# A change to a kernel

A Trainium2 kernel in Tile for eight cores. Each change is traced through the code before it is run; then its result is given, and at the end why.

## The inputs

From the reference program:

~~~python
kernel_name = 'mk_flamingo_gated_d1_seqx_r8_923132'
~~~

The reference program's inputs, by name, type and shape, before any split over the cores:

~~~text
x: bfloat16 [32, 64, 512]
ctx_4096: bfloat16 [32, 64, 512]
mask_1x1xSxS2_ff0: bfloat16 [1, 1, 64, 64]
g_xattn: bfloat16 [1]
g_ffn: bfloat16 [1]
L0_xattn_Wq: bfloat16 [4096, 512]
L0_xattn_Wk: bfloat16 [1024, 512]
L0_xattn_Wv: bfloat16 [1024, 512]
L0_xattn_Wo: bfloat16 [512, 4096]
L0_xattn_q_norm_w: bfloat16 [128]
L0_xattn_k_norm_w: bfloat16 [128]
L0_ffn_gate_w: bfloat16 [16, 512]
L0_ffn_w_gate_up: bfloat16 [16, 256, 512]
L0_ffn_w_down: bfloat16 [16, 512, 128]
L0_ffn_shared_w_gate_up: bfloat16 [1024, 512]
L0_ffn_shared_w_down: bfloat16 [512, 512]
~~~

## The kernel

This version passes the check below.

~~~python
from concourse import mybir
from concourse.masks import make_identity
import concourse.bass as bass
from concourse.libnrt import ArmIdentity
from concourse.kernels.custom_comms.operand import get_peer_info
BF = mybir.dt.bfloat16
F32 = mybir.dt.float32
FH = mybir.dt.float16
ALU = mybir.AluOpType
ACT = mybir.ActivationFunctionType
AX = mybir.AxisListType
PSUM = bass.MemoryType.PSUM
def input_shard_spec():
    C = ("core_a", "core_b", "hbm")
    return {
        "x": (C, None, None),
        "ctx_4096": (C, None, None),
        "L0_xattn_Wq": (C, None),
        "L0_xattn_Wv": (C, None),
        "L0_xattn_Wo": (None, C),
        "L0_ffn_w_gate_up": (C, None, None),
        "L0_ffn_w_down": (C, None, None),
        "L0_ffn_shared_w_gate_up": (C, None),
        "L0_ffn_shared_w_down": (C, None),
    }
def kernel(tc, ins, outs):
    nc = tc.nc
    out = outs[0]
    x, ctx = ins["x"], ins["ctx_4096"]
    Wq, Wk, Wv, Wo = (ins["L0_xattn_" + n] for n in ("Wq", "Wk", "Wv", "Wo"))
    GU, DN = ins["L0_ffn_w_gate_up"], ins["L0_ffn_w_down"]
    SGU, SD, GW = ins["L0_ffn_shared_w_gate_up"], ins["L0_ffn_shared_w_down"], ins["L0_ffn_gate_w"]
    mask = ins["mask_1x1xSxS2_ff0"]
    groups = [list(range(8))]
    NG = 8
    with (
        tc.sbuf_pool(name="per", bufs=1) as per,
        tc.sbuf_pool(name="wk", bufs=2) as wk,
        tc.tile_pool(name="psA", bufs=2, space=PSUM) as psA,
        tc.tile_pool(name="psB", bufs=1, space=PSUM) as psB,
    ):
        early_cm = tc.sbuf_pool(name="early", bufs=1)
        early = early_cm.__enter__()
        ctx_n = early.tile([128, 2, 512], BF, name="ctx_n")
        x_n = per.tile([128, 2, 512], BF, name="x_n")
        wq_n = early.tile([128, 4, 512], BF, name="wq_n")
        wk_n = early.tile([128, 8, 512], BF, name="wk_n")
        wv_n = early.tile([128, 512], BF, name="wv_n")
        wo_n = early.tile([128, 4, 512], BF, name="wo_n")
        gu_n = early.tile([128, 4, 512], BF, name="gu_n")
        dn_n = early.tile([128, 2, 4, 128], BF, name="dn_n")
        sgu_n = early.tile([128, 512], BF, name="sgu_n")
        sd_n = early.tile([64, 512], BF, name="sd_n")
        gw_n = early.tile([16, 512], BF, name="gw_n")
        maskt = per.tile([128, 64], BF, name="maskt")
        nw = per.tile([128, 2], BF, name="nw")
        gts = per.tile([128, 2], BF, name="gts")
        ctx_r = ctx[:, :, :].rearrange("(t b) s d -> (b s) t d", b=2)
        x_r = x[:, :, :].rearrange("(t b) s d -> (b s) t d", b=2)
        wk_r = Wk[:, :].rearrange("(a p) f -> p a f", p=128)
        nc.sync.dma_start(out=wq_n[:], in_=Wq[:, :].rearrange("(a p) f -> p a f", p=128))
        nc.scalar.dma_start(out=x_n[:], in_=x_r)
        nc.sync.dma_start(out=ctx_n[:], in_=ctx_r)
        nc.sync.dma_start(out=wk_n[:, 0:4, :], in_=wk_r[:, 0:4, :])
        with nc.allow_non_contiguous_dma(reason="tiny"):
            nc.sync.dma_start(out=nw[:, 0:1], in_=ins["L0_xattn_q_norm_w"][:].unsqueeze(1))
            nc.sync.dma_start(out=nw[:, 1:2], in_=ins["L0_xattn_k_norm_w"][:].unsqueeze(1))
        ET = mybir.EngineType
        order_cm = tc.manual_schedule(engines={ET.PE, ET.Activation, ET.DVE, ET.Pool})
        order_cm.__enter__()
        ident = per.tile([128, 128], BF, name="ident")
        make_identity(nc, ident[:])
        ones1 = per.tile([128, 1], BF, name="ones1")
        nc.vector.memset(ones1[:], 1.0)
        mhalf = per.tile([128, 8], F32, name="mhalf")
        nc.vector.memset(mhalf[:], -0.5)
        identh = per.tile([128, 128], FH, name="identh")
        nc.vector.tensor_copy(out=identh[:], in_=ident[:])
        iota = per.tile([128, 16], F32, name="iota")
        nc.gpsimd.iota(iota[:], [[1, 16]], base=0, channel_multiplier=0, allow_small_or_imprecise_dtypes=True)
        ptz = [per.tile([128, 2, 4, 128], FH, name=f"ptz{i}") for i in range(2)]
        rot = [0]
        inatt = []
        def big(shape, dt, name):
            if inatt:
                rot[0] = (rot[0] + 1) % 4 if inatt[0] else 2 + (rot[0] + 1) % 2
                if rot[0] < 2:
                    return psB.tile(shape, dt, name=name, tag=f"acc{rot[0]}")
                return psB.tile(shape, dt, name=name, tag="op", bufs=2)
            rot[0] = (rot[0] + 1) % 6
            if rot[0] < 2:
                return psA.tile(shape, dt, name=name, tag="big")
            if rot[0] < 4:
                return psB.tile(shape, dt, name=name, tag="op", bufs=2)
            return psB.tile(shape, dt, name=name, tag=("sp", "pt")[rot[0] - 4])
        def evac(out_ap, in_ap, eng):
            if eng == "v":
                return nc.vector.tensor_copy(out=out_ap, in_=in_ap)
            return nc.scalar.copy(out=out_ap, in_=in_ap)
        def tr4(dst, src, eng, dt=BF, rows=128):
            ps = big([128, 4, rows], dt, "ps_tr")
            for kb in range(4):
                nc.tensor.transpose(ps[:, kb, :], src[:, kb * 128:(kb + 1) * 128], (ident if dt == BF else identh)[0:rows, 0:rows])
            return evac(dst, ps[:], eng)
        def tr8(T, col, srcs, eng, dt=BF):
            ps = big([128, 2, 4, 128], dt, "ps_tr")
            for a in range(2):
                for kb in range(4):
                    nc.tensor.transpose(ps[:, a, kb, :], srcs[a][:, kb * 128:(kb + 1) * 128], (ident if dt == BF else identh)[:])
            return evac(T[:, :, col:col + 256].rearrange("p k (a f) -> p a k f", f=128), ps[:], eng)
        wq_t = [early.tile([128, 4, 256], BF, name=f"wq_t{h}") for h in range(2)]
        wo_t = [early.tile([128, 2, 512], BF, name=f"wo_t{h}") for h in range(2)]
        wv_t = early.tile([128, 4, 128], BF, name="wv_t")
        gu_t = per.tile([128, 4, 512], BF, name="gu_t")
        m_t = per.tile([128, 1792], BF, name="m_t")
        wq_all = [per.tile([128, 8, 4, 256], BF, name=f"wq_all{h}") for h in range(2)]
        wo_all = [per.tile([128, 8, 2, 512], BF, name=f"wo_all{h}") for h in range(2)]
        wkT = early.tile([128, 4, 1024], BF, name="wkT")
        wvT = early.tile([128, 8, 4, 128], BF, name="wvT")
        ctxT = early.tile([128, 4, 256], BF, name="ctxT")
        xT = per.tile([128, 4, 256], FH, name="xT")
        gT = per.tile([128, 4, 16], BF, name="gT")
        def gather(cc, dst, src, sem):
            return cc.remote_dma_broadcast_einops(dst, src, remote_sem=sem, repeat="R p f -> S p R f")
        def prep_wq(h):
            for a in range(2):
                g = tr4(wq_t[h][:, :, a * 128:(a + 1) * 128], wq_n[:, 2 * h + a, :], "vs"[a])
            return g
        def prep_wo(h):
            for j in range(2):
                ps = big([128, 4, 128], BF, "ps_wo")
                for a in range(4):
                    nc.tensor.transpose(ps[:, a, :], wo_n[:, a, (2 * h + j) * 128:(2 * h + j + 1) * 128], ident[:])
                g = evac(wo_t[h][:, j, :], ps[:].rearrange("p a f -> p (a f)"), "vs"[j])
            return g
        def after(load, dep):
            tc.add_manual_dep(load.ins, dep.ins.name, mybir.DependencyInfo(mybir.DependencyClass.Sync, mybir.DependencyReason.DATA), reason="dma queue order")
        cc_cm = tc.collective(replica_groups=groups, shared_outs=[wq_all[0][:], wq_all[1][:], wo_all[0][:], wo_all[1][:], wvT[:]], sems=5)
        cc = cc_cm.__enter__()
        def send(i, dst, src):
            inc = gather(cc, dst, src, cc.sems[i])
            cc.wait_inc(cc.sems[i], inc, acquire=[dst])
        def send_wq(h):
            send((0, 2)[h], wq_all[h][:].rearrange("p r k f -> p r (k f)"), wq_t[h][:].rearrange("p k f -> p (k f)"))
        def send_wo(h):
            send(3 + h, wo_all[h][:].rearrange("p r h f -> p r (h f)"), wo_t[h][:].rearrange("p h f -> p (h f)"))
        prep_wq(0)
        send_wq(0)
        for i in range(2):
            nc.gpsimd.memset(ptz[i][:], 0.0)
        def ln_stats(src):
            st = wk.tile([128, 6], F32, name="st")
            mv = wk.tile([128, 2], F32, name="mv")
            rs = wk.tile([128, 1], F32, name="rs")
            nc.vector.bn_stats(out=st[:], in_=src)
            nc.vector.bn_aggr(out=mv[:], in_=st[:])
            nc.vector.tensor_scalar(out=rs[:], in0=mv[:, 1:2], scalar1=1e-5, scalar2=None, op0=ALU.add)
            nc.gpsimd.tensor_tensor(out=rs[:], in0=rs[:], in1=mhalf[:, 0:1], op=ALU.pow)
            return mv, rs
        def ln_apply(src, dst, mvrs):
            mv, rs = mvrs
            return nc.vector.tensor_scalar(out=dst, in0=src, scalar1=mv[:, 0:1], scalar2=rs[:], op0=ALU.subtract, op1=ALU.mult)
        def ln_lo(src, hi_part, mvrs, lo):
            mv, rs = mvrs
            f = wk.tile([128, 512], F32, name="lnf")
            nb = wk.tile([128, 1], F32, name="nb")
            nc.vector.tensor_scalar(out=nb[:], in0=mv[:, 0:1], scalar1=rs[:], scalar2=-1.0, op0=ALU.mult, op1=ALU.mult)
            nc.scalar.activation(out=f[:], in_=src, func=ACT.Identity, scale=rs[:], bias=nb[:])
            nc.gpsimd.tensor_tensor(out=lo, in0=f[:], in1=hi_part, op=ALU.subtract)
        xh = per.tile([128, 2, 512], FH, name="xh")
        wqk = per.tile([128, 1], F32, name="wqk")
        kT = per.tile([128, 8, 256], FH, name="kT")
        v_sb = per.tile([128, 2, 1024], FH, name="v_sb")
        kh = early.tile([128, 2, 1024], FH, name="kh")
        ksq = early.tile([128, 512], F32, name="ksq")
        kss = early.tile([128, 2, 8], F32, name="kss")
        kps = {}
        def k_mm(half, t):
            hs = slice(half * 512, half * 512 + 512)
            kp = psB.tile([128, 512], F32, name="kp", tag=f"acc{t}")
            for kb in range(4):
                nc.tensor.matmul(kp[:], ctxT[:, kb, t * 128:(t + 1) * 128], wkT[:, kb, hs], start=kb == 0, stop=kb == 3)
            kps[half, t] = kp
        def k_sq2(half):
            for t in range(2):
                for g in range(4):
                    nc.scalar.activation(out=ksq[:, g * 128:(g + 1) * 128], in_=kps[half, t][:, g * 128:(g + 1) * 128], func=ACT.Square, accum_out=kss[:, t, half * 4 + g:half * 4 + g + 1])
            ks = kss[:, :, half * 4:half * 4 + 4]
            nc.vector.tensor_scalar(out=ks, in0=ks, scalar1=1.0 / 128, scalar2=1e-5, op0=ALU.mult, op1=ALU.add)
            nc.gpsimd.tensor_tensor(out=ks, in0=ks, in1=mhalf[:].rearrange("p (t g) -> p t g", t=2), op=ALU.pow)
        def k_sq(half, t):
            kp = kps[half, t]
            for g in range(4):
                nc.scalar.activation(out=ksq[:, g * 128:(g + 1) * 128], in_=kp[:, g * 128:(g + 1) * 128], func=ACT.Square, accum_out=kss[:, t, half * 4 + g:half * 4 + g + 1])
            gs = slice(half * 4, half * 4 + 4)
            nc.vector.tensor_scalar(out=kss[:, t, gs], in0=kss[:, t, gs], scalar1=1.0 / 128, scalar2=1e-5, op0=ALU.mult, op1=ALU.add)
            nc.gpsimd.tensor_tensor(out=kss[:, t, gs], in0=kss[:, t, gs], in1=mhalf[:, 0:4], op=ALU.pow)
        def k_norm(half, t):
            hs = slice(half * 512, half * 512 + 512)
            gs = slice(half * 4, half * 4 + 4)
            return nc.vector.tensor_tensor(
                out=kh[:, t, hs].rearrange("p (g f) -> p g f", f=128),
                in0=kps[half, t][:].rearrange("p (g f) -> p g f", f=128),
                in1=kss[:, t, gs].unsqueeze(2).broadcast_to([128, 4, 128]), op=ALU.mult)
        def k_tr(half, t, name="ps_k"):
            gs = slice(half * 4, half * 4 + 4)
            ps = big([128, 4, 128], FH, name)
            for g in range(4):
                nc.tensor.transpose(ps[:, g, :], kh[:, t, (half * 4 + g) * 128:(half * 4 + g + 1) * 128], identh[:])
            nc.vector.tensor_scalar(out=kT[:, gs, t * 128:(t + 1) * 128], in0=ps[:], scalar1=wqk[:], scalar2=None, op0=ALU.mult)
        mvrs = [ln_stats(x_n[:, t, :]) for t in range(2)]
        tr8(ctxT, 0, [ctx_n[:, 0, :], ctx_n[:, 1, :]], "s")
        prep_wq(1)
        gate = tr8(wkT, 0, [wk_n[:, 0, :], wk_n[:, 1, :]], "s")
        for t in range(2):
            ln_apply(x_n[:, t, :], xh[:, t, :], mvrs[t])
        tr8(wkT, 256, [wk_n[:, 2, :], wk_n[:, 3, :]], "v")
        mask2 = mask[:, :, :, :].rearrange("a b q k -> (a b q) k")
        with nc.allow_non_contiguous_dma(reason="tiny"):
            for d in (
                nc.sync.dma_start(out=wk_n[:, 4:8, :], in_=wk_r[:, 4:8, :]),
                nc.sync.dma_start(out=wv_n[:], in_=Wv[:, :]),
                nc.sync.dma_start(out=wo_n[:], in_=Wo[:, :].rearrange("(a p) f -> p a f", p=128)),
                nc.sync.dma_start(out=maskt[0:64, :], in_=mask2),
                nc.sync.dma_start(out=maskt[64:128, :], in_=mask2),
                nc.sync.dma_start(out=gts[:, 0:1], in_=ins["g_xattn"][:].unsqueeze(0).broadcast_to([128, 1])),
                nc.sync.dma_start(out=gts[:, 1:2], in_=ins["g_ffn"][:].unsqueeze(0).broadcast_to([128, 1])),
            ):
                after(d, gate)
        tr8(xT, 0, [xh[:, 0, :], xh[:, 1, :]], "v", dt=FH)
        k_mm(0, 0)
        k_mm(0, 1)
        k_sq2(0)
        k_norm(0, 0)
        k_norm(0, 1)
        nc.vector.tensor_tensor(out=wqk[:], in0=nw[:, 0:1], in1=nw[:, 1:2], op=ALU.mult)
        def warm(n):
            junk = psB.tile([128, 512], F32, name="junk", tag="sp")
            for _ in range(n):
                nc.tensor.matmul(junk[:], ctxT[:, 0, 0:128], ctxT[:, 0:2, :].rearrange("p k f -> p (k f)"), start=True, stop=True)
        warm(2)
        def late_loads(dep):
            for d in (
                nc.sync.dma_start(out=gu_n[:], in_=GU[:, :, :].rearrange("e (a p) f -> p (e a) f", p=128)),
                nc.sync.dma_start(out=dn_n[:], in_=DN[:, :, :].rearrange("e (a p) f -> p e a f", p=128)),
                nc.sync.dma_start(out=sgu_n[:], in_=SGU[:, :]),
                nc.sync.dma_start(out=sd_n[:], in_=SD[:, :]),
                nc.sync.dma_start(out=gw_n[:], in_=GW[:, :]),
            ):
                after(d, dep)
        def ffn_gu(a, eng):
            tr8(gu_t, a * 256, [gu_n[:, 2 * a, :], gu_n[:, 2 * a + 1, :]], eng)
        def ffn_dn(eng):
            ps = big([128, 8, 128], BF, "ps_dn")
            for e in range(2):
                for a in range(4):
                    nc.tensor.transpose(ps[:, e * 4 + a, :], dn_n[:, e, a, :], ident[:])
            evac(m_t[:, 768:1792].rearrange("p (a f) -> p a f", a=8), ps[:], eng)
        def v_proj(half, t, eng):
            hs = slice(half * 512, half * 512 + 512)
            vp = big([128, 512], F32, "vp")
            for kb in range(4):
                nc.tensor.matmul(vp[:].rearrange("p (r f) -> p r f", r=4), ctxT[:, kb, t * 128:(t + 1) * 128], wvT[:, half * 4:half * 4 + 4, kb, :], start=kb == 0, stop=kb == 3)
            evac(v_sb[:, t, hs], vp[:], eng)
        oT = per.tile([128, 32, 256], FH, name="oT")
        acc = {}
        st_ = [dict() for _ in range(NG)]
        def hi(i):
            return i // 4, 2 * (i % 4)
        def q_mm(i, hp):
            half, s0 = hi(i)
            qp = psA.tile([128, 2, 256], F32, name="qp", tag="big")
            for j in range(2):
                for kb in range(4):
                    nc.tensor.matmul(qp[:, j, :], wq_all[half][:, s0 + hp, kb, j * 128:(j + 1) * 128], xT[:, kb, :], start=kb == 0, stop=kb == 3)
            st_[i]["qp", hp] = qp
        def q_ev(i, hp):
            d = st_[i]
            if hp == 0:
                d["q"] = wk.tile([128, 4, 4, 64], FH, name="q_sb")
                d["q2"] = wk.tile([128, 4, 4, 64], BF, name="q2")
            qv = d["qp", hp][:].rearrange("p j (b s) -> p j b s", s=64)
            qo = d["q"][:, :, hp * 2:hp * 2 + 2, :].rearrange("p b j s -> p j b s")
            return (nc.vector.tensor_copy if hp else nc.scalar.copy)(out=qo, in_=qv)
        def q_sq(i, hp):
            d = st_[i]
            nc.scalar.activation(out=d["q2"][:, :, hp * 2:hp * 2 + 2, :], in_=d["q"][:, :, hp * 2:hp * 2 + 2, :], func=ACT.Square)
        def s_mm(i):
            d = st_[i]
            _, s0 = hi(i)
            d["ssq"] = ssq = psB.tile([128, 8], F32, name="ssq", tag="pt")
            d["sp"] = sp = psB.tile([128, 8, 64], F32, name="sp", tag="sp")
            for hp in range(2):
                for b in range(4):
                    n = hp * 4 + b
                    nc.tensor.matmul(ssq[:, n:n + 1], d["q2"][:, b, hp * 2:hp * 2 + 2, :].rearrange("p j s -> p (j s)"), ones1[:], start=True, stop=True)
            for hp in range(2):
                for b in range(4):
                    n = hp * 4 + b
                    nc.tensor.matmul(sp[:, n, :], d["q"][:, b, hp * 2:hp * 2 + 2, :].rearrange("p j s -> p (j s)"), kT[:, s0 + hp, b * 64:(b + 1) * 64], start=True, stop=True)
        def bsl(t):
            return slice(0, 4) if t is None else slice(2 * t, 2 * t + 2)
        def hb(ap):
            return ap.rearrange("p (h b) -> p h b", b=4)
        def hbk(ap):
            return ap.rearrange("p (h b) k -> p h b k", b=4)
        def c_tiles(i):
            d = st_[i]
            if "rq" not in d:
                d["rq"] = wk.tile([128, 8], F32, name="rq")
                d["t1"] = wk.tile([128, 8, 64], F32, name="t1")
                d["nm"] = wk.tile([128, 8], F32, name="nm")
                d["ex"] = wk.tile([128, 8, 64], FH, name="ex")
                d["sm"] = wk.tile([128, 8], F32, name="sm")
                d["pr"] = wk.tile([128, 8, 64], FH, name="pr")
            return d
        def c_rq(i, t=None):
            d = c_tiles(i)
            rq, bs = hb(d["rq"][:])[:, :, bsl(t)], bsl(t)
            nc.vector.tensor_scalar(out=rq, in0=hb(d["ssq"][:])[:, :, bs], scalar1=128e-5, scalar2=None, op0=ALU.add)
            nc.gpsimd.tensor_tensor(out=rq, in0=rq, in1=hb(mhalf[:])[:, :, bs], op=ALU.pow)
        def bc(ap, t):
            return hb(ap)[:, :, bsl(t)].unsqueeze(3).broadcast_to([128, 2, 4 if t is None else 2, 64])
        def c_t1(i, t=None):
            d = c_tiles(i)
            t1 = hbk(d["t1"][:])[:, :, bsl(t)]
            nc.vector.tensor_tensor(out=t1, in0=hbk(d["sp"][:])[:, :, bsl(t)], in1=bc(d["rq"][:], t), op=ALU.mult)
            nc.gpsimd.tensor_tensor(out=t1, in0=t1, in1=maskt[:].unsqueeze(1).unsqueeze(1).broadcast_to([128, 2, 4 if t is None else 2, 64]), op=ALU.add)
        def c_max(i, t=None):
            d = c_tiles(i)
            nc.vector.tensor_reduce(out=hb(d["nm"][:])[:, :, bsl(t)], in_=hbk(d["t1"][:])[:, :, bsl(t)], axis=AX.X, op=ALU.max)
        def c_sub(i, t=None):
            d = c_tiles(i)
            t1 = hbk(d["t1"][:])[:, :, bsl(t)]
            nc.gpsimd.tensor_tensor(out=t1, in0=t1, in1=bc(d["nm"][:], t), op=ALU.subtract)
        def c_exp(i, t=None):
            d = c_tiles(i)
            nc.scalar.activation(out=hbk(d["ex"][:])[:, :, bsl(t)], in_=hbk(d["t1"][:])[:, :, bsl(t)], func=ACT.Exp)
        def c_sum(i, t=None):
            d = c_tiles(i)
            sm = hb(d["sm"][:])[:, :, bsl(t)]
            nc.vector.tensor_reduce(out=sm, in_=hbk(d["ex"][:])[:, :, bsl(t)], axis=AX.X, op=ALU.add)
        def c_rcp(i):
            sm = st_[i]["sm"]
            nc.vector.reciprocal(out=sm[:], in_=sm[:])
        def c_prm(i, t=None):
            d = c_tiles(i)
            nc.vector.tensor_tensor(out=hbk(d["pr"][:])[:, :, bsl(t)], in0=hbk(d["ex"][:])[:, :, bsl(t)], in1=bc(d["sm"][:], t), op=ALU.mult)
        def pt_mm(i, t=None):
            d = st_[i]
            tl = range(2) if t is None else [t]
            pt = psB.tile([128, 2, 2, 128], FH, name="pt", tag="pt")
            for tt in tl:
                for hp in range(2):
                    nc.tensor.transpose(pt[:, tt, hp, :], hbk(d["pr"][:])[:, hp, 2 * tt:2 * tt + 2, :].rearrange("p b k -> p (b k)"), identh[:])
            z = ptz[i % 2]
            ts = slice(0, 2) if t is None else slice(t, t + 1)
            for half in range(2):
                pp = slice(half * 64, half * 64 + 64)
                nc.scalar.copy(out=z[pp, ts, :, pp], in_=pt[pp, ts].rearrange("p t hp (j s) -> p t (hp j) s", s=64))
        def pv_mm(i, tl=(0, 1)):
            _, s0 = hi(i)
            z = ptz[i % 2]
            for t in tl:
                op_ = psB.tile([128, 4, 128], F32, name="op_", tag="op", bufs=2)
                for hp in range(2):
                    nc.tensor.matmul(op_[:, 2 * hp:2 * hp + 2, :], v_sb[:, t, (s0 + hp) * 128:(s0 + hp + 1) * 128], z[:, t, 2 * hp:2 * hp + 2, :], start=True, stop=True)
                st_[i]["op", t] = op_
        def o_ev(i, tl=(0, 1), eng="s"):
            for t in tl:
                evac(oT[:, i * 4:i * 4 + 4, t * 128:(t + 1) * 128], st_[i]["op", t][:], eng)
        def o_mm(t, i, j0=0, j1=4):
            half, s0 = hi(i)
            if t not in acc:
                acc[t] = psB.tile([128, 512], F32, name=f"at{t}", tag=f"acc{t}")
            for j in range(j0, j1):
                hd = i * 4 + j
                nc.tensor.matmul(acc[t][:], oT[:, hd, t * 128:(t + 1) * 128], wo_all[half][:, s0 + j // 2, j % 2, :], start=hd == 0, stop=hd == 31)
        late_ = {}
        def open_ffn():
            cc_cm.__exit__(None, None, None)
            early_cm.__exit__(None, None, None)
            late_["cm"] = tc.tile_pool(name="late", bufs=1, reuse_waits="tile")
            late_["p"] = late_["cm"].__enter__()
            late_["gu"] = gu_all = late_["p"].tile([128, 8, 4, 512], BF, name="gu_all")
            late_["m"] = m_all = late_["p"].tile([128, 8, 1792], BF, name="m_all")
            with tc.collective(replica_groups=groups, shared_outs=[gu_all[:], m_all[:]], sems=2, stream="ffn") as c2:
                inc2 = gather(c2, gu_all[:].rearrange("p r k f -> p r (k f)"), gu_t[:].rearrange("p k f -> p (k f)"), c2.sems[0])
                inc3 = gather(c2, m_all[:], m_t[:], c2.sems[1])
                c2.wait_inc(c2.sems[0], inc2, acquire=[gu_all[:]])
                c2.wait_inc(c2.sems[1], inc3, acquire=[m_all[:]])
        inatt.append(0)
        rot[0] = 0
        tg = per.tile([128, 2], F32, name="tg")
        q_mm(0, 0)
        q_ev(0, 0)
        q_mm(0, 1)
        q_ev(0, 1)
        q_sq(0, 0)
        q_sq(0, 1)
        send_wq(1)
        q_mm(1, 0)
        q_ev(1, 0)
        k_tr(0, 0)
        k_tr(0, 1)
        tr8(wkT, 512, [wk_n[:, 4, :], wk_n[:, 5, :]], "v")
        s_mm(0)
        c_rq(0)
        tr8(wkT, 768, [wk_n[:, 6, :], wk_n[:, 7, :]], "s")
        tr4(wv_t[:], wv_n[:], "v")
        send(1, wvT[:].rearrange("p r k f -> p r (k f)"), wv_t[:].rearrange("p k f -> p (k f)"))
        q_mm(1, 1)
        late_loads(q_ev(1, 1))
        q_sq(1, 0)
        q_sq(1, 1)
        c_t1(0)
        k_mm(1, 0)
        k_mm(1, 1)
        k_sq2(1)
        s_mm(1)
        c_rq(1)
        c_max(0)
        c_sub(0)
        prep_wo(0)
        q_mm(2, 0)
        q_ev(2, 0)
        k_norm(1, 0)
        k_norm(1, 1)
        q_mm(2, 1)
        q_ev(2, 1)
        prep_wo(1)
        inatt[0] = 1
        k_tr(1, 0)
        k_tr(1, 1)
        q_sq(2, 0)
        q_sq(2, 1)
        c_t1(1)
        c_exp(0)
        send_wo(0)
        v_proj(0, 0, "v")
        s_mm(2)
        c_rq(2)
        ffn_gu(0, "s")
        v_proj(0, 1, "s")
        send_wo(1)
        for i in range(3, NG):
            j1, j2, j3 = i - 1, i - 2, i - 3
            c_max(j2)
            c_sub(j2)
            c_sum(j3)
            c_rcp(j3)
            c_prm(j3)
            q_mm(i, 0)
            q_ev(i, 0)
            c_t1(j1)
            q_sq(i, 0)
            q_mm(i, 1)
            q_ev(i, 1)
            pt_mm(j3)
            q_sq(i, 1)
            c_exp(j2)
            if i >= 4:
                o_mm(0, i - 4)
            else:
                ffn_gu(1, "v")
                v_proj(1, 0, "s")
                tr4(m_t[:, 0:512].rearrange("p (k f) -> p k f", k=4), sgu_n[:], "v")
                ffn_dn("v")
                v_proj(1, 1, "s")
                tr4(m_t[:, 512:768].rearrange("p (k f) -> p k f", k=4), sd_n[:], "v", rows=64)
                tr4(gT[:], gw_n[:], "s", rows=16)
            pv_mm(j3)
            o_ev(j3)
            s_mm(i)
            c_rq(i)
            if i == 3:
                nc.scalar.activation(out=tg[:], in_=gts[:], func=ACT.Tanh)
                open_ffn()
        c_sum(5)
        c_rcp(5)
        c_prm(5)
        c_max(6)
        c_sub(6)
        c_t1(7)
        o_mm(1, 0)
        o_mm(1, 1)
        pt_mm(5)
        c_exp(6)
        c_sum(6)
        c_max(7)
        c_sub(7)
        c_rcp(6)
        c_prm(6)
        o_mm(0, 4)
        pv_mm(5)
        o_ev(5)
        o_mm(1, 2)
        o_mm(1, 3)
        c_exp(7)
        pt_mm(6)
        c_sum(7)
        c_rcp(7)
        c_prm(7)
        o_mm(0, 5)
        o_mm(1, 4)
        pv_mm(6)
        pt_mm(7)
        o_ev(6, eng="v")
        o_mm(1, 5)
        pv_mm(7)
        o_ev(7, (0,))
        o_ev(7, (1,), eng="v")
        o_mm(0, 6)
        o_mm(0, 7)
        o_mm(1, 6)
        o_mm(1, 7)
        late, late_cm, gu_all, m_all = late_["p"], late_["cm"], late_["gu"], late_["m"]
        at = acc
        inatt.clear()
        x1 = late.tile([128, 2, 512], F32, name="x1")
        x2h = xh
        x2T = xT
        x2l = late.tile([128, 2, 512], FH, name="x2l")
        x2lT = late.tile([128, 4, 256], FH, name="x2lT")
        cT = late.tile([16, 256], FH, name="cT")
        silu_warm = wk.tile([128, 1], F32, name="silu_warm")
        nc.scalar.activation(out=silu_warm[:], in_=mhalf[:, 0:1], func=ACT.Silu)
        def ln2_a(t):
            nc.vector.scalar_tensor_tensor(out=x1[:, t, :], in0=at[t][:], scalar=tg[:, 0:1], in1=x_n[:, t, :], op0=ALU.mult, op1=ALU.add)
            return ln_stats(x1[:, t, :])
        def x2_tr(t, src, dst):
            for h in range(2):
                ps = big([128, 2, 128], FH, "ps_x2")
                for k in range(2):
                    kb = 2 * h + k
                    nc.tensor.transpose(ps[:, k, :], src[:, t, kb * 128:(kb + 1) * 128], identh[:])
                evac(dst[:, 2 * h:2 * h + 2, t * 128:(t + 1) * 128], ps[:], "vs"[h])
        def router_a(t):
            lp = psB.tile([128, 16], F32, name="lp", tag=f"acc{t}")
            for part in range(2):
                for kb in range(4):
                    nc.tensor.matmul(lp[:], (x2T, x2lT)[part][:, kb, t * 128:(t + 1) * 128], gT[:, kb, :], start=part + kb == 0, stop=part + kb == 4)
            lg = wk.tile([128, 16], F32, name="lg")
            nc.vector.tensor_copy(out=lg[:], in_=lp[:])
            mx = wk.tile([128, 8], F32, name="mx")
            ix = wk.tile([128, 8], mybir.dt.uint32, name="ix")
            ixf = wk.tile([128, 2], F32, name="ixf")
            nc.vector.max(out=mx[:], in_=lg[:])
            dd = wk.tile([128, 1], F32, name="dd")
            nc.vector.tensor_tensor(out=dd[:], in0=mx[:, 0:1], in1=mx[:, 1:2], op=ALU.subtract)
            nc.scalar.activation(out=dd[:], in_=dd[:], func=ACT.Tanh, scale=0.5)
            nc.vector.max_index(out=ix[:], in_max=mx[:], in_values=lg[:])
            nc.vector.tensor_copy(out=ixf[:], in_=ix[:, 0:2])
            w12 = wk.tile([128, 2], F32, name="w12")
            nc.gpsimd.tensor_scalar(out=w12[:, 0:1], in0=dd[:], scalar1=0.5, scalar2=0.5, op0=ALU.mult, op1=ALU.add)
            nc.gpsimd.tensor_scalar(out=w12[:, 1:2], in0=dd[:], scalar1=-0.5, scalar2=0.5, op0=ALU.mult, op1=ALU.add)
            c1 = wk.tile([128, 16], F32, name="c1")
            c2 = wk.tile([128, 16], F32, name="c2")
            cb = wk.tile([128, 16], FH, name="cb")
            nc.gpsimd.tensor_scalar(out=c1[:], in0=iota[:], scalar1=ixf[:, 0:1], scalar2=w12[:, 0:1], op0=ALU.is_equal, op1=ALU.mult)
            nc.gpsimd.tensor_scalar(out=c2[:], in0=iota[:], scalar1=ixf[:, 1:2], scalar2=w12[:, 1:2], op0=ALU.is_equal, op1=ALU.mult)
            nc.gpsimd.tensor_tensor(out=cb[:], in0=c1[:], in1=c2[:], op=ALU.add)
            return cb
        c_dram = [nc.dram_tensor(f"c_dram{t}", [16, 128], FH) for t in range(2)]
        c_all = wo_all[0][:].rearrange("p r h f -> p (r h f)")[:, 0:4096].bitcast(FH).rearrange("p (u e t) -> p u e t", u=2, e=16)
        def router_b(t, cb):
            ts = slice(t * 128, (t + 1) * 128)
            cp = big([16, 128], FH, "cp")
            nc.tensor.transpose(cp[:], cb[:], identh[:])
            nc.vector.tensor_copy(out=cT[:, ts], in_=cp[:])
            nc.sync.dma_start(out=c_dram[t][:, :], in_=cT[:, ts])
            nc.sync.dma_start(out=c_all[:, t], in_=c_dram[t][:, :].unsqueeze(0).broadcast_to([128, 16, 128]))
        wq_flat = [w[:].rearrange("p r k f -> p (r k f)") for w in wq_all]
        acts = wq_flat[1][:, 0:5120].rearrange("p (i t) -> p i t", t=256)
        tms, cbps = {}, {}
        def up(i, t=None):
            ts = slice(0, 256) if t is None else slice(t * 128, t * 128 + 128)
            n = ts.stop - ts.start
            gp = big([128, 2, n], F32, "gp")
            for j in range(2):
                for kb in range(4):
                    if i < 4:
                        w = m_all[:, j * 4 + i, kb * 128:(kb + 1) * 128]
                    else:
                        r, el = (i - 4) // 2, (i - 4) % 2
                        o = el * 256 + j * 128
                        w = gu_all[:, r, kb, o:o + 128]
                    nc.tensor.matmul(gp[:, j, :], w, x2T[:, kb, ts], start=kb == 0, stop=kb == 3)
            sg = wk.tile([128, 256], BF, name="sg", bufs=3)
            nc.scalar.activation(out=sg[:, ts], in_=gp[:, 0, :], func=ACT.Silu)
            nc.vector.tensor_tensor(out=acts[:, i, ts], in0=gp[:, 1, :], in1=sg[:, ts], op=ALU.mult)
        def combine(t, i0, i1):
            ts = slice(t * 128, (t + 1) * 128)
            nc.vector.tensor_tensor(out=acts[:, i0:i1, ts], in0=acts[:, i0:i1, ts], in1=c_all[:, t, i0 - 4:i1 - 4, :], op=ALU.mult)
        mr0 = ln2_a(0)
        ln_apply(x1[:, 0, :], x2h[:, 0, :], mr0)
        x2_tr(0, x2h, x2T)
        mr1 = ln2_a(1)
        ln_apply(x1[:, 1, :], x2h[:, 1, :], mr1)
        up(0, 0)
        up(1, 0)
        ln_lo(x1[:, 0, :], x2h[:, 0, :], mr0, x2l[:, 0, :])
        for i in range(2, 6):
            up(i, 0)
        x2_tr(1, x2h, x2T)
        up(6, 0)
        up(7, 0)
        x2_tr(0, x2l, x2lT)
        ln_lo(x1[:, 1, :], x2h[:, 1, :], mr1, x2l[:, 1, :])
        up(0, 1)
        up(1, 1)
        cb0 = router_a(0)
        up(2, 1)
        up(3, 1)
        x2_tr(1, x2l, x2lT)
        up(4, 1)
        up(5, 1)
        cb1 = router_a(1)
        router_b(0, cb0)
        up(6, 1)
        up(7, 1)
        up(8)
        up(9)
        router_b(1, cb1)
        for i in range(10, 20):
            up(i)
            if i == 17:
                combine(0, 4, 16)
        combine(0, 16, 20)
        y_bf = wq_flat[1][:, 5120:6144].rearrange("p (t f) -> p t f", t=2)
        y_all = [wq_flat[0][:, 0:4096].rearrange("p (r f) -> p r f", r=8)] + [wq_flat[0][:, 4096 + h * 2048:6144 + h * 2048].rearrange("p (r f) -> p r f", r=8) for h in range(2)]
        out_r = out[:, :, :].rearrange("(r t b) s d -> t (b s) r d", t=2, b=2)
        def down(ps, t, c0, cn):
            for i in range(20):
                if i < 4:
                    r0, rn = c0 // 64, cn // 64
                    w = m_all[:, r0:r0 + rn, 512 + i * 64:512 + (i + 1) * 64]
                    o = ps.rearrange("p (r f) -> p r f", r=rn)
                else:
                    r, el = (i - 4) // 2, (i - 4) % 2
                    w = m_all[:, r, 768 + el * 512 + c0:768 + el * 512 + c0 + cn]
                    o = ps
                nc.tensor.matmul(o, acts[:, i, t * 128:(t + 1) * 128], w, start=i == 0, stop=i == 19)
        at_logical = {a.logical: a.pa for a in (ArmIdentity(k, n=128) for k in range(128))}
        def ship(cc, n, t, c0, cn):
            src = y_bf[:, t, c0:c0 + cn]
            for arm in tc.SwitchCoreId([ET.Pool], n=128):
                rank = arm.logical % 8
                base = arm.logical - rank
                root = at_logical[base]
                if rank:
                    peer = get_peer_info(arm.pa, root)
                    cc.remote_dma(y_all[n][:, rank, :], src, remote_sem=cc.sems[n], pid=root.pnc, routing_id=root.rid, dma_engine_mask=peer.peer_dma_mask)
                else:
                    if n == 0:
                        cc.wait_entry_barrier(synchronizes=[y_all[n]])
                    total = sum(get_peer_info(at_logical[base + r], root).peer_dma_mask.bit_count() for r in range(1, 8))
                    cc.wait_inc(cc.sems[n], total, acquire=[y_all[n]])
            nc.scalar.dma_start(out=out_r[t][:, 0, c0:c0 + cn], in_=src)
            nc.sync.dma_start(out=out_r[t][:, 1:8, c0:c0 + cn], in_=y_all[n][:, 1:8, :])
        def finish_y(ps, t, c0, cn):
            nc.vector.scalar_tensor_tensor(out=y_bf[:, t, c0:c0 + cn], in0=ps, scalar=tg[:, 1:2], in1=x1[:, t, c0:c0 + cn], op0=ALU.mult, op1=ALU.add)
        with tc.collective(replica_groups=groups, shared_outs=y_all, sems=3, stream="out") as cc:
            yp = psB.tile([128, 512], F32, name="yp0", tag="acc0")
            down(yp[:], 0, 0, 512)
            combine(1, 4, 20)
            finish_y(yp[:], 0, 0, 512)
            ship(cc, 0, 0, 0, 512)
            for h in range(2):
                yh = psB.tile([128, 256], F32, name="yh", tag=("acc1", "acc0")[h])
                down(yh[:], 1, h * 256, 256)
                finish_y(yh[:], 1, h * 256, 256)
                ship(cc, 1 + h, 1, h * 256, 256)
        order_cm.__exit__(None, None, None)
        late_cm.__exit__(None, None, None)
~~~

## The check

Each version is built for the chip and then run in the instruction-level simulator with its race detector on. The run must end, and the outputs must be finite and agree with the reference within bounds. A version can fail by a data race, a semaphore race, a deadlock, NaN or inf, wrong values, a read of memory that it has not written, or a refusal by the build. The simulator fills memory that was never written with NaN and refuses most reads of bytes that still belong to an earlier tile. Tile gives a tile its slot at its first write; tiles of one tag take their slots in the order in which the code first writes them, while other ready work may be reordered; a deadlock over slots is found when the kernel is built. The race detector takes semaphore waits and drains, with what follows from them, as order. Queue order serves between TensorE's matmuls and transposes, except in the row-tile case below; on another engine it does not order a compute instruction's write after an earlier compute instruction's read, whatever the distance. It also counts as data races, when nothing orders them, two engines on one PSUM bank and 32-partition quadrant, reads included; two matmuls from different row tiles of one tiling mode into one bank and quadrant; and two Pool instructions in which different Q7 cores both read or both write the same 16 partitions, the cores being counted from each operand's start partition. A wait on an engine's compute instruction covers its earlier compute instructions. Most reads of SBUF or PSUM bytes last written under another tensor's name are refused, padding included.

## Change 1, to the kernel above

~~~diff
--- before.py
+++ after.py
@@ -102,8 +102,8 @@
             for kb in range(4):
                 nc.tensor.transpose(ps[:, kb, :], src[:, kb * 128:(kb + 1) * 128], (ident if dt == BF else identh)[0:rows, 0:rows])
             return evac(dst, ps[:], eng)
-        def tr8(T, col, srcs, eng, dt=BF):
-            ps = big([128, 2, 4, 128], dt, "ps_tr")
+        def tr8(T, col, srcs, eng, dt=BF, tag=None):
+            ps = psB.tile([128, 2, 4, 128], dt, name="ps_tr", tag=tag) if tag else big([128, 2, 4, 128], dt, "ps_tr")
             for a in range(2):
                 for kb in range(4):
                     nc.tensor.transpose(ps[:, a, kb, :], srcs[a][:, kb * 128:(kb + 1) * 128], (ident if dt == BF else identh)[:])
@@ -231,8 +231,6 @@
         k_mm(0, 0)
         k_mm(0, 1)
         k_sq2(0)
-        k_norm(0, 0)
-        k_norm(0, 1)
         nc.vector.tensor_tensor(out=wqk[:], in0=nw[:, 0:1], in1=nw[:, 1:2], op=ALU.mult)
         def warm(n):
             junk = psB.tile([128, 512], F32, name="junk", tag="sp")
@@ -396,18 +394,20 @@
         q_ev(0, 0)
         q_mm(0, 1)
         q_ev(0, 1)
+        k_norm(0, 0)
+        k_norm(0, 1)
         q_sq(0, 0)
         q_sq(0, 1)
         send_wq(1)
         q_mm(1, 0)
         q_ev(1, 0)
+        tr8(wkT, 512, [wk_n[:, 4, :], wk_n[:, 5, :]], "s", tag="sp")
         k_tr(0, 0)
         k_tr(0, 1)
-        tr8(wkT, 512, [wk_n[:, 4, :], wk_n[:, 5, :]], "v")
+        tr8(wkT, 768, [wk_n[:, 6, :], wk_n[:, 7, :]], "v", tag="pt")
+        tr4(wv_t[:], wv_n[:], "v")
         s_mm(0)
         c_rq(0)
-        tr8(wkT, 768, [wk_n[:, 6, :], wk_n[:, 7, :]], "s")
-        tr4(wv_t[:], wv_n[:], "v")
         send(1, wvT[:].rearrange("p r k f -> p r (k f)"), wv_t[:].rearrange("p k f -> p (k f)"))
         q_mm(1, 1)
         late_loads(q_ev(1, 1))
@@ -430,6 +430,7 @@
         q_ev(2, 1)
         prep_wo(1)
         inatt[0] = 1
+        v_proj(0, 0, "s")
         k_tr(1, 0)
         k_tr(1, 1)
         q_sq(2, 0)
@@ -437,11 +438,10 @@
         c_t1(1)
         c_exp(0)
         send_wo(0)
-        v_proj(0, 0, "v")
+        v_proj(0, 1, "v")
         s_mm(2)
         c_rq(2)
         ffn_gu(0, "s")
-        v_proj(0, 1, "s")
         send_wo(1)
         for i in range(3, NG):
             j1, j2, j3 = i - 1, i - 2, i - 3
@@ -467,13 +467,14 @@
                 tr4(m_t[:, 0:512].rearrange("p (k f) -> p k f", k=4), sgu_n[:], "v")
                 ffn_dn("v")
                 v_proj(1, 1, "s")
+            pv_mm(j3)
+            o_ev(j3)
+            if i == 3:
                 tr4(m_t[:, 512:768].rearrange("p (k f) -> p k f", k=4), sd_n[:], "v", rows=64)
                 tr4(gT[:], gw_n[:], "s", rows=16)
-            pv_mm(j3)
-            o_ev(j3)
             s_mm(i)
             c_rq(i)
-            if i == 3:
+            if i == 4:
                 nc.scalar.activation(out=tg[:], in_=gts[:], func=ACT.Tanh)
                 open_ffn()
         c_sum(5)
@@ -528,13 +529,13 @@
         def ln2_a(t):
             nc.vector.scalar_tensor_tensor(out=x1[:, t, :], in0=at[t][:], scalar=tg[:, 0:1], in1=x_n[:, t, :], op0=ALU.mult, op1=ALU.add)
             return ln_stats(x1[:, t, :])
-        def x2_tr(t, src, dst):
+        def x2_tr(t, src, dst, engs="vs"):
             for h in range(2):
                 ps = big([128, 2, 128], FH, "ps_x2")
                 for k in range(2):
                     kb = 2 * h + k
                     nc.tensor.transpose(ps[:, k, :], src[:, t, kb * 128:(kb + 1) * 128], identh[:])
-                evac(dst[:, 2 * h:2 * h + 2, t * 128:(t + 1) * 128], ps[:], "vs"[h])
+                evac(dst[:, 2 * h:2 * h + 2, t * 128:(t + 1) * 128], ps[:], engs[h])
         def router_a(t):
             lp = psB.tile([128, 16], F32, name="lp", tag=f"acc{t}")
             for part in range(2):
@@ -596,33 +597,37 @@
         ln_apply(x1[:, 0, :], x2h[:, 0, :], mr0)
         x2_tr(0, x2h, x2T)
         mr1 = ln2_a(1)
-        ln_apply(x1[:, 1, :], x2h[:, 1, :], mr1)
         up(0, 0)
         up(1, 0)
+        up(2, 0)
+        ln_apply(x1[:, 1, :], x2h[:, 1, :], mr1)
+        for i in range(3, 6):
+            up(i, 0)
+        x2_tr(1, x2h, x2T, "ss")
+        up(6, 0)
         ln_lo(x1[:, 0, :], x2h[:, 0, :], mr0, x2l[:, 0, :])
-        for i in range(2, 6):
-            up(i, 0)
-        x2_tr(1, x2h, x2T)
-        up(6, 0)
         up(7, 0)
+        up(0, 1)
+        up(1, 1)
+        up(2, 1)
+        up(3, 1)
         x2_tr(0, x2l, x2lT)
         ln_lo(x1[:, 1, :], x2h[:, 1, :], mr1, x2l[:, 1, :])
-        up(0, 1)
-        up(1, 1)
+        up(4, 1)
         cb0 = router_a(0)
-        up(2, 1)
-        up(3, 1)
-        x2_tr(1, x2l, x2lT)
-        up(4, 1)
         up(5, 1)
-        cb1 = router_a(1)
-        router_b(0, cb0)
         up(6, 1)
         up(7, 1)
         up(8)
+        x2_tr(1, x2l, x2lT)
+        router_b(0, cb0)
         up(9)
+        cb1 = router_a(1)
+        up(10)
+        up(11)
+        up(12)
         router_b(1, cb1)
-        for i in range(10, 20):
+        for i in range(13, 20):
             up(i)
             if i == 17:
                 combine(0, 4, 16)
~~~

### Trace

1. Hunks in order.
 - `tr8` gains `tag=None`; with a tag it allocates from psB under that tag instead of `big`.
 - `k_norm(0,0)` and `k_norm(0,1)` move from after `k_sq2(0)` to after `q_ev(0,1)`; they read acc0/acc1.
 - `tr8(wkT, 512)` goes before `k_tr(0,*)` with tag "sp" on ACT; `tr8(wkT, 768)` and `tr4(wv_t)` go before `s_mm(0)`, the former with tag "pt" on DVE.
 - `v_proj(0,0)` moves before `k_tr(1,0)` on ACT; `v_proj(0,1)` moves before `s_mm(2)` on DVE.
 - In the loop at i==3, the `tr4` calls for sd_n and gw_n move after `pv_mm`/`o_ev`. The tanh and `open_ffn` move to the end of i==4.
 - `x2_tr` gains `engs`. In the tail, `ln_apply`, `ln_lo`, `x2_tr`, the routers and the `up` calls are reordered; the last loop becomes `range(13, 20)`.

2. Is the tagged tile legal? `[128, 2, 4, 128]` BF is 1024 × 2 = 2048 bytes, one bank. The tag "sp" already holds `[128, 8, 64]` F32, 2048 bytes, and `big` already placed such tiles under ("sp", "pt") before attention. The pool does not grow. The evacuation reads two-byte data from PSUM on ACT and DVE, and the Trainium skill's PSUM page allows reads of any dtype at element alignment. The writes are transposes of unit step and even runs of 128, so every pair fills an aligned word.

3. Can "sp" or "pt" stall? Order on "sp": `junk` from `warm(2)` (written by PE, never read), `ps_tr` for columns 512, then `sp` of `s_mm(0)`. `ps_tr` is read by a `nc.scalar.copy` issued before `s_mm(0)`, and that copy waits only for PE transposes ahead of it. On "pt": `ps_tr` for columns 768 with a DVE evacuation, then `ssq`. In the kernel before the change, `sp` of `s_mm(0)` was still unread (`c_t1(0)` comes later) when these transposes ran; the move to sp/pt is safe only because they now precede `s_mm(0)`. They do.

4. Does the delayed `k_norm` lose its banks? kps[0,0] is in acc0 and kps[0,1] in acc1. `inatt.append(0)` precedes the q calls, so `big` computes `2 + (rot+1)%2`, that is 2 or 3, the tag "op". `q_mm` uses psA "big". Nothing takes acc until `k_mm(1,0)`, which is written after `k_norm(0,*)`. kss columns 0:4 are rewritten by nobody meanwhile; `k_sq2(1)` touches 4:8 and comes later. `k_tr(0,0)` reads kh after both norms. wqk is still written on DVE before `k_tr`.

5. Does `k_norm` behind `q_ev(0,1)` make a cycle? DVE waits for `q_mm(0,1)`, which waits for wq_all[0], whose send was issued near the start. That send needs `prep_wq(0)`. The Pool powers of `k_sq2(0)` precede. No step of the wq gather needs `k_norm`, so the wait ends.

6. Engine order around `s_mm(0)`. PE: tr8(512), k_tr(0,0), k_tr(0,1), tr8(768), tr4(wv), s_mm(0). DVE: kT scale twice, evacuation of 768, evacuation of wv_t, c_rq(0). ACT: q_ev(1,0), evacuation of 512. Each consumer follows its producer. wk_n[:, 4:8] and wv_n are loads depending on `gate`, which is far earlier. `send(1)` still follows `tr4(wv_t...)`.

7. v_proj earlier: who writes wvT? `send(1)` contains `cc.wait_inc(..., acquire=[dst])` and was issued before `q_mm(1,1)`; `v_proj(0,0)` comes after `prep_wo(1)`. Peers issue the same send before any read of wvT, so no cross-core cycle arises. `inatt[0] = 1` lets `big` return acc0/acc1; kps[1,*] sit there, but `k_norm(1,0)` and `k_norm(1,1)` are already written, so slots release from earlier DVE work. `k_tr(1,*)` still precedes `s_mm(2)`, the first user of heads 4 and 5.

8. Iteration i=3. `big` calls rotate over acc0, acc1, op, op, each with its own evacuation. `pv_mm(0)` takes two "op" tiles, and `o_ev(0)` reads both on ACT before the moved `tr4` calls. v_sb is complete for half 0 before `pv_mm(0)`, and for half 1 in the same else branch. The sd_n transposes have 64 rows and the gw_n ones 16, all starting at partition 0, so row tile position stays 0. m_t[:, 512:768] and gT are written before `open_ffn`.

9. Iteration i=4: `o_mm(0, 0)` allocates acc0 for the long accumulation. Every earlier acc0 user has an evacuation already issued, and no `big` call occurs in i≥4. Could a later `big` want acc0? `inatt.clear()` comes after `o_mm(1, 7)` and stops acc use by `big`. `o_mm` reads wo_all[0], acquired in `send_wo(0)`, while cc is still open; v_proj reads wvT the same way under its own acquire.

10. `open_ffn` one trip later: `early` closes at i=4. Its last readers (sd_n, gw_n transposes, ctxT, wvT) are in i=3; nothing in i=4 names an early tile. gu_all and m_all reuse that space under `reuse_waits="tile"`. Sources gu_t and m_t[0:1792] are all written (0:512, 512:768, 768:1792, and gu_t columns 0:512). tg is written at i==4 and first read in `ln2_a(0)`.

11. Tail, x2T. `x2_tr(0,...)` writes columns 0:128, then up(0..5, 0) read only those. `ln_apply` for t=1 follows `ln2_a(1)`, then `x2_tr(1, x2h, x2T, "ss")` writes 128:256 ahead of `up(0, 1)`. `up(8)` reads both halves afterwards. mv and rs have two buffers, taken by mr0 and mr1, and no third `ln_stats` follows.

12. Routers. x2l[0] is written by `ln_lo` before `up(7, 0)`, transposed after `up(3, 1)`, and used by `router_a(0)` after `up(4, 1)`. x2l[1] is written next, transposed after `up(8)`, and used by `router_a(1)` after `up(9)`. cb has two buffers for cb0 and cb1. lp uses acc0, then acc1, both free once `ln2_a` has read them; yp0 takes acc0 after the lg copy.

13. Coverage of `up`: 0..7 for t=0 and t=1, then 8, 9, 10, 11, 12 and 13..19 in full. No index is lost or doubled. At i=17 `combine(0, 4, 16)` covers experts already made; `router_b(0, cb0)` precedes it. `combine(1, 4, 20)` follows `router_b(1, cb1)` and precedes `down` on t=1.

14. Weighing: no fault was found. The riskiest change is the pair of tagged `tr8` tiles on sp/pt, closed by their evacuations standing before `s_mm(0)`; next is the later `open_ffn`, closed by the last early readers standing in i=3. The internals of the collective's exit are not printed. The forecast is that the version passes.

Verdict before the run: it passes the check (chance of passing: 88 in 100).

### Result

The version passed the check.

## Why change 1 passed

A near version deadlocked:

~~~text
concourse.bass_interp.DeadlockException: Deadlock detected!
Tile ps_tr_662 (needed by I-663, InstMatmult from kernel.py::103) is waiting for a slot of tag 'op' of pool 'psB' (bufs=2); all of that tag's slots are held by op__656, op__659.
If the tiles on a line above must be live at the same time, raise bufs= for their tag or give some of them another tag.
Core 0, ins I-664, InstMatmult from kernel.py::103 deadlocked waiting for instruction I-663, InstMatmult from kernel.py::103 to start in instruction I-664
Core 0, ins I-665, InstMatmult from kernel.py::103 deadlocked waiting for instruction I-664, InstMatmult from kernel.py::103 to start in instruction I-665
[cut]
~~~

From that version to this one:

~~~diff
--- before.py
+++ after.py
@@ -469,8 +469,8 @@
                 v_proj(1, 1, "s")
             pv_mm(j3)
+            o_ev(j3)
             if i == 3:
                 tr4(m_t[:, 512:768].rearrange("p (k f) -> p k f", k=4), sd_n[:], "v", rows=64)
                 tr4(gT[:], gw_n[:], "s", rows=16)
-            o_ev(j3)
             s_mm(i)
             c_rq(i)
~~~

The change moves two `tr4` calls of `i == 3` behind `pv_mm(j3)`, and they draw on the same PSUM tag as `pv_mm`. Counting `big` from `rot[0] = 0`, the seven calls while `inatt[0]` is 0 leave `rot` at 3. With `inatt[0] = 1`, five calls before the loop give acc0, acc1, op, op, acc0; in `i == 3`, `ffn_gu(1)` gives acc1, then op, op, acc0, acc1. The moved `tr4` of `sd_n` and that of `gw_n` therefore take the two slots of "op". `pv_mm(0)` has just filled both slots with `op_` tiles, which only `o_ev(0)` reads.

In this version `o_ev(j3)` stands before both `tr4` calls, so the slots empty with no later instruction needed. In the near version it stood after them. The message says this: `ps_tr_662` waits for tag 'op' (bufs=2), held by `op__656` and `op__659`. The `ps_tr` is likely the `sd_n` one. The loop closes through ACT under `manual_schedule`: `o_ev` copies on ACT behind the copy into `gT`, which needs the `gw_n` transposes, queued on PE behind the blocked ones. The rule, that a tag's slot frees only after its tile's last accessor, here the reader `o_ev(0)`, comes from the code and the message. In the kernel before the change, both `tr4` calls preceded `pv_mm(j3)`.

On a chip. No chip run of this version is shown, and a pass in the simulator leaves that open.

The trace in hindsight. The forecast was right. Step 8 decided it: "`o_ev(0)` reads both on ACT before the moved `tr4` calls" is the line that matters, though the step never counted that both calls land on "op" and step 14 named sp/pt as the riskiest instead.

Step 3 is false in "was still unread (`c_t1(0)` comes later) when these transposes ran": before the change, `tr8(wkT, 512, ...)` preceded `s_mm(0)`; only the 768 one followed it. "Safe only because they now precede `s_mm(0)`" falls with it: the 768 tile takes "pt", where it would have followed `ssq`, and `c_rq(0)` already read that ahead of the old place.

Step 2 is false in "already placed such tiles": counting `rot` before attention, "sp" and "pt" got from `big` only the 1024-byte `[128, 4, 128]` tiles of `prep_wq(1)`. Its conclusion holds, since a PSUM tile is padded to a whole bank.

The pass settles, for the simulator, the later `open_ffn` in step 10, whose collective exit is not printed.

To carry over. When a transpose that takes its PSUM tile from a rotating tag moves behind tiles of that tag, count the rotation to see which slots it gets, and check that the readers that free them stand, in their engine's fixed order, ahead of everything that waits for it.
